# A change to a kernel

A Trainium2 kernel in raw Bass. Each change is traced through the code before it is run; then its result is given, and at the end why.

## The inputs

From the reference program:

~~~python
kernel_name = 'mk_decoder_preln_d2_seqx_r4_db0a2b'
~~~

The reference program's inputs, by name, type and shape:

~~~text
x: float32 [16, 112, 256]
ctx_1024: float32 [16, 375, 256]
mask_Bx1xSxS2_if1: int32 [16, 1, 112, 375]
mask_Bx1xSxS2_bk0: bool [16, 1, 112, 375]
L0_attn_qkv_w: float32 [3072, 256]
L0_attn_z_w: float32 [1024, 256]
L0_attn_b_w: float32 [8, 256]
L0_attn_a_w: float32 [8, 256]
L0_attn_conv_w: float32 [3072, 1, 4]
L0_attn_dt_bias: float32 [8]
L0_attn_A_log: float32 [8]
L0_attn_norm_w: float32 [128]
L0_attn_out_w: float32 [256, 1024]
L0_xattn_Wv: float32 [256, 256]
L0_xattn_Wk: float32 [256, 256]
L0_xattn_Wq: float32 [256, 256]
L0_xattn_Wo: float32 [256, 256]
L0_xattn_bo: float32 [256]
L0_ffn_gate_w: float32 [8, 256]
L0_ffn_gate_b: float32 [8]
L0_ffn_expert_w: float32 [8, 256, 256]
L0_ffn_expert_b: float32 [8, 256]
L1_attn_Wq: float32 [256, 256]
L1_attn_Wk: float32 [256, 256]
L1_attn_Wv: float32 [256, 256]
L1_xattn_Wq: float32 [256, 256]
L1_xattn_bq: float32 [256]
L1_xattn_Wk: float32 [256, 256]
L1_xattn_bk: float32 [256]
L1_xattn_Wv: float32 [256, 256]
L1_xattn_bv: float32 [256]
L1_xattn_Wo: float32 [256, 256]
L1_xattn_bo: float32 [256]
L1_ffn_w1_w: float32 [1024, 256]
L1_ffn_w1_s: float32 [1024]
L1_ffn_w2_w: float32 [1024, 256]
L1_ffn_w2_s: float32 [1024]
L1_ffn_h1_w: float32 [1024, 1024]
L1_ffn_h1_s: float32 [1024]
L1_ffn_h2_w: float32 [1024, 1024]
L1_ffn_h2_s: float32 [1024]
L1_ffn_w3_w: float32 [256, 1024]
L1_ffn_w3_s: float32 [256]
~~~

## The kernel

This version passes the check below. Parts that the changes do not touch are left out, as marked.

~~~python
from contextlib import ExitStack
import numpy as np
import concourse.bass as bass
from concourse import mybir
F32 = mybir.dt.float32
BF16 = mybir.dt.bfloat16
I32 = mybir.dt.int32
U8 = mybir.dt.uint8
ACT = mybir.ActivationFunctionType
ALU = mybir.AluOpType
AXX = mybir.AxisListType.X
B, T, D = 16, 112, 256
S2 = 375
KD = D // 128
# ... lines 15 to 19 left out
XH, XD = 16, 16
CK = 125
NC = S2 // CK
EXPERTS = 8
HID = 1024
HT = HID // 128
# ... lines 26 to 31 stand in the diff
PAIRS = T // PAIR
HALF = BLOCK // 2
NEAR, MID, FAR = PAIR, 2 * PAIR, 3 * PAIR
# ... lines 35 to 41 left out
w_first kq_w0 kq_w1 vz_w0 vz_w1 w_moe w_x1 w_ffn x_in0 x_in1 x_in2 x_in3 c_ident c_ba c_gdn setup_dve setup_act setup_pool out_done hidden_w0 hidden_w1
ln ln_rstd xn lnT lnT_act lnT_dve
# ... lines 44 to 51 stand in the diff
w12 silu h0 h12 combined mixed gelu y_ps y ffn_x
"""
# ... lines 54 to 63 left out
def heads_of(ap):
    return ap.rearrange("p (h t) -> p h t", h=XH)
def memory(nc, ctx):
    k = Box()
    def sb(name, shape, dt=F32):
        return ctx.enter_context(nc.sbuf_tensor(name, shape, dt))
    k.x = sb("x", [T, B, D])
    k.ident = sb("ident", [128, 128])
# ... lines 72 to 76 left out
    kq_w = sb("kq_w", [128, 2, 2 * KD * 128])
# ... lines 78 to 89 left out
    k.k_bias = sb("k_bias", [128, 4])
    k.q_bias = sb("q_bias", [128, 4])
    k.c_var = sb("c_var", [T, 1])
    k.c_rstd = sb("c_rstd", [T, 1])
# ... lines 94 to 109 left out
    k.xT = sb("xT", [128, KD, GT])
# ... lines 111 to 117 left out
    k.ps = ctx.enter_context(nc.psum_tensor("ps", [128, 8, 512], F32))
    late = k.hw[1][:, :, :].rearrange("p a b -> p (a b)")
# ... lines 120 to 133 left out
    k.M = [four(w) for w in (k.big_a[0:T, 4, 0:G * FAR], spare[:, 2 * G * DK:2 * G * DK + G * FAR])]
    k.R = [p3(k.big_a[0:T, 6, :]), p3(k.big_b[0:T, 7, :])]
    at = 2 * G * DK + G * FAR
    k.A, k.A_less = four(spare[:, at:at + G * MID]), four(spare[:, at + G * MID:at + G * FAR])
# ... lines 138 to 142 left out
    at, pieces = 0, []
# ... lines 144 to 152 left out
    k.kq_w, k.vz_w = ([w[:, p, :].rearrange("p (n k c) -> p n k c", n=2, k=KD) for p in range(2)] for w in (kq_w, vz_w))
# ... lines 154 to 157 left out
    taken = [0, 0]
    def room(n, where, dt=F32, parts=128):
        words = n if dt == F32 or dt == I32 else (n + 1) // 2
        words += words % 2
        at = taken[where]
        taken[where] += words
        assert taken[where] <= HT * HID
        t = (late, late1)[where][0:parts, at:at + words]
# ... lines 166 to 185 stand in the diff
    k.onT = k.big_b[:, 2, 0:KD * T]
    k.gateT = k.big_a[0:EXPERTS, 0, :]
    k.moe_xT = [k.big_a[:, 5:7, :], k.big_a[:, 1:3, :]]
    k.v_attn = k.big_a[0:T, 0:3, :].rearrange("p a b -> p (a b)")[:, 0:G * D].rearrange("p (g d) -> p g d", g=G)
# ... lines 190 to 202 left out
    k.S2, k.S3, k.S4 = [], [], []
# ... lines 204 to 214 left out
        ins = dve.bn_stats(k.stats[:, j, :], k.x[:, first + j, :])
# ... lines 216 to 218 left out
        ins = dve.bn_aggr(k.mean_var[:, j, :], k.stats[:, j, :])
# ... lines 220 to 225 left out
        ins = dve.tensor_scalar(k.xn[:, j, :], k.x[:, first + j, :], k.mean_var[:, j, 0:1], k.rstd[:, j:j + 1],
                                ALU.subtract, ALU.mult)
# ... lines 228 to 237 left out
        ins = pe.transpose(k.ps[:, bank, j * T:(j + 1) * T], k.xn[:, j, c * 128:(c + 1) * 128], k.ident[0:T, 0:T])
# ... lines 239 to 265 left out
        ins = dve.bn_stats(stats[:, q, :], k.x[:, q, :])
# ... lines 267 to 269 left out
        ins = dve.bn_aggr(mean_var[:, q, :], stats[:, q, :])
    ins.then_inc(s["ln"], 1)
    dve.wait_ge(s["ln"], nth(g, 3, 1))
    at = slice(G * g, G * g + G)
# ... lines 274 to 281 left out
        ins = dve.tensor_scalar(start_xn(k, g)[:, j, :], k.x[:, q, :], mean_var[:, q, 0:1], rstd[:, q:q + 1],
                                ALU.subtract, ALU.mult)
    ins.then_inc(s["xn"], 1)
def start_dve_gate_in(dve, k, s):
    (y, t1, t2, bb), _, _, _, _ = start_tiles(k)
# ... lines 287 to 290 left out
        at = slice(G * g, G * g + G)
        dve.tensor_tensor(y[:, at, :], ba[:, :, HEADS:], k.dt_bias[:, :].unsqueeze(1).to_broadcast([T, G, HEADS]), ALU.add)
        ins = dve.tensor_copy(bb[:, at, :], ba[:, :, 0:HEADS])
    ins.then_inc(s["ba_in"], 1)
def start_dve_gate_out(dve, k, s):
    (y, t1, t2, bb), _, _, _, _ = start_tiles(k)
# ... lines 297 to 303 left out
    (y, t1, t2, bb), _, _, _, _ = start_tiles(k)
# ... lines 305 to 320 left out
    at = slice(G * g, G * g + G)
# ... lines 322 to 338 left out
        ins = pe.matmul(k.ps[0:16, gate_bank(g), 0:GT], k.ba_w[:, c, :], k.gdn_xT[:, g, c, :], start=(c == 0), stop=(c == KD - 1))
# ... lines 340 to 343 left out
        ins = pe.transpose(k.ps[0:T, gate_bank(g), GT + j * 16:GT + (j + 1) * 16], k.gate_cols[g % 2][:, PER_SEQ[j]], k.ident[0:16, 0:16])
# ... lines 345 to 355 left out
    (y, t1, t2, bb), _, _, _, _ = start_tiles(k)
# ... lines 357 to 359 left out
    act.activation(t1, t1, ACT.Exp, scale=-1.0).then_inc(s["soft_plus"], 1)
    act.activation(bb, bb, ACT.Exp, scale=-1.0).then_inc(s["soft_plus"], 1)
# ... lines 362 to 367 left out
def is_unit(u):
    return 0 <= u < UNITS
# ... lines 370 to 402 left out
def join_halves(dve, k, s, h, part):
    first = SMALL_DONE * h + 2 * HALF - 3 + 2 * part
    N = k.NI[:, 0:BLOCK * BLOCK].rearrange("p (m t) -> p t m", m=BLOCK)
# ... lines 406 to 409 left out
    if part == 0:
        rows, cols, to = inverse[:, 0:HALF, 0:HALF], N[:, HALF:, 0:HALF], between
    else:
        rows, cols, to = between, inverse[:, HALF:, HALF:].rearrange("p n t -> p t n"), inverse[:, 0:HALF, HALF:]
# ... lines 414 to 447 left out
def gdn_pe(pe, k, s):
    ps = k.ps
# ... lines 450 to 479 left out
    def values(f, slot):
        h, g = f // NG, f % NG
        if slot == 6:
            pe.wait_ge(s[f"vz_w{h % 2}"], 16 * (h // 2 + 1))
            if f:
                pe.wait_ge(s["W0"], f)
            else:
                pe.wait_ge(s["ba_in"], 1)
            project(k.vz_w[h % 2][:, V_], k.gdn_xT[:, g], 3, "proj_vz")
        elif slot == 8:
            if is_late(f - 1):
                pe.wait_ge(s["N0"], UNITS)
                pe.wait_ge(s["sz"], f)
            elif f >= 2:
                pe.wait_ge(s["gdn_x"], f - 1)
            project(k.vz_w[h % 2][:, Z_], k.gdn_xT[:, g], gate_z_bank(f), "proj_vz")
        elif slot == 13:
            pe.wait_ge(s["conv_v"], nth(f, 3, 2))
            for j, c in enumerate(PER_SEQ):
                ins = pe.transpose(ps[0:T, 3, j * DK:(j + 1) * DK], k.vT[:, c], k.ident[:, :])
            ins.then_inc(s["vtok"], 1)
    def solve(u, part):
        h, g = u // NG, u % NG
        M, R = k.M[u % 2], k.R[u % 2]
        if part == "M":
            pe.wait_ge(s["N0"], u + 1)
            pe.wait_ge(s[f"dn_in{h % 2}"], 192 * (h // 2 + 1))
            if is_late(u):
                pe.wait_ge(s["QG"], UNITS)
                pe.wait_ge(s["M"], u)
            elif u:
                pe.wait_ge(s["R_sum"], u)
            for j, c in enumerate(PER_SEQ):
                ins = pe.matmul(ps[0:T, matrix_bank(u), j * FAR:(j + 1) * FAR], k.N0[u % RINGS][:, c],
                                k.Dn[h % 2][:, g * G + j, 0:FAR], start=True, stop=True)
            ins.then_inc(s["M_ps"], 1)
        elif part == "R":
            pe.wait_ge(s["QG"], max(u + 1, AHEAD))
            if u:
                pe.wait_ge(s["R"], u)
            for j, c in enumerate(PER_SEQ):
                ins = pe.matmul(ps[0:T, 7, c], k.Dn[h % 2][:, g * G + j, :], k.QG[u % RINGS][:, c], start=True, stop=True)
            ins.then_inc(s["R_ps"], 1)
        elif part == "Y1":
            pe.wait_ge(s["M"], u + 1)
            pe.wait_ge(s["R"], u + 1)
            for j in range(G):
                ins = pe.matmul(ps[0:FAR, 5, j * FAR:(j + 1) * FAR], M[:, j, :], R[:, j, NEAR:], start=(j == 0), stop=True,
                                skip_group_check=True)
            ins.then_inc(s["Y1"], 1)
        elif part == "Y2":
            pe.wait_ge(s["A"], u + 1)
            for j in range(G):
                ins = pe.matmul(ps[0:MID, 5, j * FAR + NEAR:(j + 1) * FAR], M[0:FAR, j, 0:MID], k.A[0:FAR, j, :],
                                start=False, stop=True, skip_group_check=True)
            ins.then_inc(s["Y2"], 1)
        elif part == "Y3":
            pe.wait_ge(s["less"], u + 1)
            for j in range(G):
                ins = pe.matmul(ps[0:NEAR, 5, j * FAR + MID:(j + 1) * FAR], M[0:FAR, j, 0:NEAR], k.A_less[0:FAR, j, :],
                                start=False, stop=True, skip_group_check=True)
            ins.then_inc(s["Y3"], 1)
# ... lines 542 to 550 left out
    def tail(u, slot):
        if slot == 2:
            pe.wait_ge(s["On"], u + 1)
            pe.wait_ge(s["sz"], min(u + 2, UNITS))
            if is_late(u):
                pe.wait_ge(s["gdn_x"], u)
            for j in range(G):
                ins = pe.transpose(ps[:, 4, j * T:(j + 1) * T], k.On[:, j * DK:(j + 1) * DK], k.ident[0:T, 0:T])
            ins.then_inc(s["oT"], 1)
        elif slot == 4:
            pe.wait_ge(s["gated"], u + 1)
            if u:
                pe.wait_ge(s["gdn_x"], u)
            else:
                pe.wait_ge(s["w_first"], W_FIRST)
            for j in range(G):
                ins = pe.matmul(ps[0:T, out_banks(u)[j // 2], (j % 2) * D:(j % 2 + 1) * D], k.oT[:, j * T:(j + 1) * T],
                                k.gdn_out_w[:, u // NG, :], start=True, stop=True)
                if u == UNITS - 1 and j == 1:
                    ins.then_inc(s["out"], 1)
            ins.then_inc(s["out"], 1)
# ... lines 572 to 608 left out
    for u in range(UNITS - AHEAD):
# ... lines 610 to 625 left out
        solve(u + 1, "R")
        values(u + 1, 13)
    for u in range(UNITS - AHEAD, UNITS):
# ... lines 629 to 643 stand in the diff
            solve(u + 1, "R")
        out_of(u)
        if more:
# ... lines 647 to 654 left out
def gdn_act(act, k, s):
    ps = k.ps
# ... lines 657 to 671 left out
    def values(f, slot):
        h = f // NG
        if slot == 6:
            act.wait_ge(s["proj_vz"], 2 * f + 1)
            act.activation(k.vT, ps[:, 3, 0:GT], ACT.Copy, scale=k.taps[:, h, 2, TAPS - 1:TAPS]).then_inc(s["tap_v"], 1)
        elif slot == 8:
            act.wait_ge(s["proj_vz"], 2 * f + 2)
            act.activation(k.zT, ps[:, gate_z_bank(f), 0:GT], ACT.Tanh, scale=0.5).then_inc(s["tanh"], 1)
        elif slot == 13:
            act.wait_ge(s["vtok"], f + 1)
            if f >= 2:
                act.wait_ge(s["O"], f - 1)
            act.activation(k.W0[f % 2], ps[0:T, 3, 0:G * DK], ACT.Copy).then_inc(s["W0"], 1)
    def solve(u, part):
        if part == "R":
            act.wait_ge(s["R_ps"], u + 1)
            if u >= 2:
                act.wait_ge(s["O"], u - 1)
            act.activation(k.R[u % 2], p3(ps[0:T, 7, 0:GT]), ACT.Copy).then_inc(s["R"], 1)
        elif part == "A":
            act.wait_ge(s["Y1"], u + 1)
            if u:
                act.wait_ge(s["less"], u)
            act.activation(k.A[0:FAR], four(ps[0:FAR, 5, 0:G * FAR])[:, :, NEAR:], ACT.Copy).then_inc(s["A"], 1)
# ... lines 696 to 740 left out
    for u in range(UNITS - AHEAD):
# ... lines 742 to 748 left out
        values(u + 1, 6)
        squares(u)
        values(u + 1, 8)
# ... lines 752 to 763 stand in the diff
    squares(UNITS - 1)
# ... lines 765 to 769 left out
def gdn_dve(dve, k, s):
    ps = k.ps
    def other_taps(h, n, bank, dst, tapped, done, at):
        dve.wait_ge(s[tapped[0]], tapped[1])
        for i in range(1, TAPS):
            dve.scalar_tensor_tensor(p3(dst)[:, :, i:], p3(ps[:, bank, 0:GT])[:, :, 0:T - i],
                                     k.taps[:, h, n, TAPS - 1 - i:TAPS - i], p3(dst)[:, :, i:], ALU.mult, ALU.add).then_inc(s[done], 1)
# ... lines 777 to 800 left out
    def values(f, slot):
        h = f // NG
        if slot == 7:
            other_taps(h, 2, 3, k.vT, ("tap_v", f + 1), "conv_v", 3 * f)
        elif slot == 9:
            dve.wait_ge(s["tanh"], f + 1)
            if is_late(f - 1):
                dve.wait_ge(s["gated"], f - 1)
            dve.scalar_tensor_tensor(k.sz[f % 2], k.zT, 1.0, ps[:, gate_z_bank(f), 0:GT], ALU.add, ALU.mult).then_inc(s["sz"], 1)
    def solve(u, part):
        y_ps = four(ps[0:FAR, 5, 0:G * FAR])
        if part == "M":
            dve.wait_ge(s["M_ps"], u + 1)
            if u >= 2:
                dve.wait_ge(s["Y3"], u - 1)
            dve.tensor_tensor(k.M[u % 2], four(ps[0:T, matrix_bank(u), 0:G * FAR]),
                              k.off_blocks[:, 0:FAR].unsqueeze(1).to_broadcast([T, G, FAR]), ALU.mult).then_inc(s["M"], 1)
        elif part == "less":
            dve.wait_ge(s["Y2"], u + 1)
            if u:
                dve.wait_ge(s["Y3"], u)
            dve.tensor_tensor(k.A_less[0:FAR], y_ps[:, :, MID:], k.A[0:FAR, :, NEAR:], ALU.subtract).then_inc(s["less"], 1)
        elif part == "R":
            dve.wait_ge(s["Y3"], u + 1)
            R = k.R[u % 2][0:FAR, :, NEAR:]
            dve.tensor_tensor(R, R, y_ps, ALU.add).then_inc(s["R_sum"], 1)
    def tail(u, slot):
        g = u % NG
        if slot == 3:
            dve.wait_ge(s["oT"], u + 1)
            if u == 0:
                dve.wait_ge(s["setup_dve"], 1)
            dve.scalar_tensor_tensor(k.oT, ps[:, 4, 0:GT], k.norm_w[:, 0:1], k.sz[u % 2], ALU.mult, ALU.mult).then_inc(s["gated"], 1)
        elif slot == 5:
            dve.wait_ge(s["out"], u + 1)
            for n in range(G // 2):
                xs = k.x[:, g * G + 2 * n:g * G + 2 * n + 2, :]
                if u == UNITS - 1 and n == 1:
                    dve.wait_ge(s["out"], u + 2)
                ins = dve.tensor_tensor(xs, xs, two(ps[0:T, out_banks(u)[n], :]), ALU.add)
            ins.then_inc(s["gdn_x"], 1)
    def rows(h, ts):
# ... lines 843 to 876 left out
            dve.tensor_scalar(k.norm_w[:, :], k.norm_w[:, :], -0.5, None, ALU.mult).then_inc(s["setup_dve"], 1)
# ... lines 878 to 910 left out
    for u in range(UNITS - AHEAD, UNITS):
        more = is_unit(u + 1)
        h4, h3, h2 = head_due(u, 4), head_due(u, 3), head_due(u, 2)
        if h4 is not None:
            rows(h4, range(1, 4))
        if h3 is not None:
            rows(h3, range(7, HALF + 2))
# ... lines 918 to 932 stand in the diff
            join(dve, k, s, h2, 3)
        tail(u - 1, 5)
# ... lines 935 to 941 stand in the diff
        h, g = a // NG, a % NG
# ... lines 943 to 946 left out
        pool.tensor_tensor(cum, cum, k.gate_rows[:, 0, h, G * g:G * g + G].unsqueeze(2).to_broadcast([T, G, T]), ALU.add).then_inc(s["logs"], 1)
# ... lines 948 to 991 left out
def gdn_sp(sp, k, s, a):
# ... lines 993 to 1021 left out
        for e, at in enumerate((FIRST, SECOND)):
# ... lines 1023 to 1052 left out
    def weights(name, h):
# ... lines 1054 to 1086 left out
QUADS = 4
RING = 8
POOL_BANKS = 6
LN_NEXT = (LN_MOE, LN_FFN)
def is_sequence(c):
    return 0 <= c < B
def quad_at(step):
    return step // QUADS, step % QUADS
def score_bank(Q, r):
    return (8 * Q + r) % POOL_BANKS
# ... lines 1097 to 1109 stand in the diff
        sp.wait_ge(s["proj_kq"], 2 * UNITS)
        sp.wait_ge(s["proj_vz"], 2 * UNITS)
# ... lines 1112 to 1116 left out
    for seq in range(2 if l == 0 else 0, B):
        sp.wait_ge(s["v_proj"], base + seq - 1)
        cross_in_sp(sp, k, s, a, l, seq)
def cross_head_pe(pe, k, s, l, part):
    ps, w, n = k.ps, k.xw[l], l * B
    if part == 0:
# ... lines 1123 to 1133 stand in the diff
            ins = pe.transpose(ps[:, HEAD_V, c * T:(c + 1) * T], k.c_xn[:, c * 128:(c + 1) * 128], k.ident[0:T, 0:T])
# ... lines 1135 to 1141 stand in the diff
        for m in range(KD):
            for c in range(KD):
                ins = pe.matmul(ps[:, HEAD_Q, m * T:(m + 1) * T], w["q"][:, c, m * 128:(m + 1) * 128], k.xT[:, c, 0:T],
                                start=(c == 0), stop=(c == KD - 1))
        ins.then_inc(s["q_proj"], 1)
def cross_head_act(act, k, s, l, part):
    n = l * B
    if part == 0:
# ... lines 1150 to 1152 left out
        if l:
            act.wait_ge(s["k_bias"], 1)
        cross_keys_act(act, k, s, l, 0, 0, HEAD_K)
# ... lines 1156 to 1162 stand in the diff
        cross_queries_act(act, k, s, l, 0, HEAD_Q)
def cross_norm_act(act, k, s, l, seq, bank):
    n = l * B + seq
    act.wait_ge(s["xnT"], n + 1)
    act.activation(k.xT[:, :, 0:T], k.ps[:, bank, 0:KD * T].rearrange("p (k t) -> p k t", k=KD), ACT.Copy).then_inc(s["xT"], 1)
def cross_keys_act(act, k, s, l, seq, m, bank):
    n = l * B + seq
    act.wait_ge(s["k_proj"], 2 * n + m + 1)
    if n >= 2:
        act.wait_ge(s["ST"], XH * (n - 1))
# ... lines 1173 to 1176 left out
def cross_queries_act(act, k, s, l, seq, bank):
# ... lines 1178 to 1191 left out
    ins.then_inc(s["qz"], 1)
def cross_head_dve(dve, k, s, l, part):
    if part == 0 and l == 0:
        dve.wait_ge(s["w_first"], W_FIRST)
        dve.wait_ge(s["gdn_x"], UNITS - NG + 1)
        cross_norm_dve(dve, k, s, 0, 0, 0)
        dve.wait_ge(s["R_ps"], UNITS)
# ... lines 1199 to 1207 stand in the diff
        cross_norm_dve(dve, k, s, 1, 0, 0)
        for m in range(KD):
            for z in range(2):
                at = slice(2 * m + z, 2 * m + z + 1)
                dve.tensor_scalar(k.k_bias[:, at], k.xb_col[:, 1, m:m + 1], k.k_keep[:, z:z + 1], k.k_keep[:, 2 + z:3 + z],
                                  ALU.mult, ALU.add)
# ... lines 1214 to 1233 stand in the diff
        if n:
            dve.wait_ge(s["c_xn"], n)
        dve.bn_stats(k.stats[:, 0, :], k.x[:, seq, :]).then_inc(s["c_ln"], 1)
        dve.wait_ge(s["c_ln"], 3 * n + 1)
        dve.bn_aggr(k.mean_var[:, 0, :], k.stats[:, 0, :]).then_inc(s["c_ln"], 1)
        dve.wait_ge(s["c_ln"], 3 * n + 2)
        dve.tensor_scalar(k.c_var[:, :], k.mean_var[:, 0, 1:2], 1e-5, None, ALU.add).then_inc(s["c_ln"], 1)
    else:
        dve.wait_ge(s["c_rstd"], n + 1)
        if n:
            dve.wait_ge(s["xnT"], n)
        dve.tensor_scalar(k.c_xn, k.x[:, seq, :], k.mean_var[:, 0, 0:1], k.c_rstd[:, :], ALU.subtract, ALU.mult).then_inc(s["c_xn"], 1)
# ... lines 1246 to 1248 left out
    pool.tensor_tensor(k.c_rstd[:, :], k.c_var[:, :], k.minus_half[:, 0:1], ALU.pow).then_inc(s["c_rstd"], 1)
def cross_pe(pe, k, s, l):
    ps, w, base = k.ps, k.xw[l], l * B
    last = QUADS * (base + B) - 1
    def scores(seq, q):
        n, m, z = base + seq, q // 2, q % 2
        Q = 4 * n + q
        if q == 0:
            pe.wait_ge(s["k_sb"], 4 * n + 2)
            pe.wait_ge(s["qz"], n + 1)
            if n == B:
                pe.wait_ge(s["V"], 2 * n + 1)
        elif q == 1:
            pe.wait_ge(s["V"], 2 * n + 1)
            if n == B:
                pe.wait_ge(s["attn_x"], 2 * NG)
        elif q == 2:
# ... lines 1266 to 1272 stand in the diff
            if r < 2 and Q:
                pe.wait_ge(s["max"], 4 * Q - 1 + r)
            elif r >= 2 and Q >= 2:
                pe.wait_ge(s["exp"], 4 * Q - 9 + r)
            rows = slice(32 * r, 32 * r + 32)
            pe.matmul(ps[0:T, score_bank(Q, r), 0:S2], k.Qz[n % 2][rows, z, m, :], k.Kx[n % 2][rows, z, m, :],
                      start=True, stop=True).then_inc(s["S"], 1)
    def maxima(seq, q):
        Q = 4 * (base + seq) + q
        pe.wait_ge(s["max"], 4 * Q + 4)
        if Q:
            pe.wait_ge(s["exp"], 4 * Q - 1)
        pe.transpose(ps[:, turned_bank(Q, 0), NC * T:(NC + 1) * T], k.neg_max[:, q % 2, :], k.ident[0:T, 0:T]).then_inc(s["max_T"], 1)
    def turned(seq, q):
        n, m, z = base + seq, q // 2, q % 2
        Q = 4 * n + q
# ... lines 1289 to 1293 left out
        for c in range(NC):
            for r in range(4):
                rows = slice(32 * r, 32 * r + 32)
                ins = pe.matmul(ps[0:CK, turned_bank(Q, r), c * T:(c + 1) * T], k.Kx[n % 2][rows, z, m, c * CK:(c + 1) * CK],
                                k.Qx[Q % 2][rows, :], start=True, stop=True)
                if c == NC - 1:
                    ins.then_inc(s["ST"], 1)
    def apply(seq, q):
        n = base + seq
        Q = 4 * n + q
        pe.wait_ge(s["weights0"], Q + 1)
        pe.wait_ge(s["weights"], 3 * (Q + 1))
        if q == 0:
            pe.wait_ge(s["V"], 2 * (n + 1))
# ... lines 1308 to 1321 stand in the diff
            pe.wait_ge(s[f"ctx{n % 2}"], 16 * (n // 2 + 1))
            pe.wait_ge(s["qz"], n + 1)
# ... lines 1324 to 1339 stand in the diff
        pe.wait_ge(s["c_xn"], n + 1)
        for c in range(KD):
# ... lines 1342 to 1355 stand in the diff
                          start=(c == 0), stop=(c == KD - 1))
        values(n, 2, KD * T).then_inc(s["q_proj"], 1)
    def values_01(seq):
        n = base + seq
        if seq:
            pe.wait_ge(s["k_sb"], 4 * n + 4)
# ... lines 1362 to 1364 left out
        values(n, 1, D).then_inc(s["v_proj"], 1)
# ... lines 1366 to 1388 left out
    def output_back(seq):
        n = base + seq
        pe.wait_ge(s["on"], n + 1)
        if seq == B - 2:
            pe.wait_ge(s["lnT_dve"], (LN_MOE + 1, LN_FFN + KD)[l])
        for c in range(KD):
            ins = pe.transpose(ps[:, 7, c * T:(c + 1) * T], k.on[:, c * 128:(c + 1) * 128], k.ident[0:T, 0:T])
        ins.then_inc(s["onT_ps"], 1)
    def output(seq):
        n = base + seq
        pe.wait_ge(s["onT"], n + 1)
        if is_sequence(seq + 2):
            pe.wait_ge(s["k_sb"], 4 * n + 12)
        for c in range(KD):
            ins = pe.matmul(ps[0:T, 7, 0:D], k.onT[:, c * T:(c + 1) * T], w["o"][:, c, :],
                            start=(c == 0), stop=(c == KD - 1))
        ins.then_inc(s["o_proj"], 1)
    def early(seq, q):
# ... lines 1407 to 1415 left out
        elif (seq, q) == (B - 1, 2):
            pe.wait_ge(s["V"], 2 * (n + 1))
            ln_pe_half(pe, k, s, LN_NEXT[l], 0, 7)
        elif (seq, q) == (B - 1, 3):
            pe.wait_ge(s["on"], n)
            ln_pe_half(pe, k, s, LN_NEXT[l], 1, 7)
        elif l == 0 and (seq, q) == (B, 0):
            pe.wait_ge(s["w_moe"], 64)
# ... lines 1424 to 1447 stand in the diff
        ago, a_q = quad_at(step - 2)
# ... lines 1449 to 1486 left out
def cross_act(act, k, s, l):
    ps, base = k.ps, l * B
# ... lines 1489 to 1527 stand in the diff
                    act.wait_ge(s["o_proj"], n - 1)
                if l == 0:
                    ins = act.activation(k.onT, ps[:, 7, 0:KD * T], ACT.Copy)
# ... lines 1531 to 1535 left out
    for step in range((B + 1) * QUADS + 1):
        seq, q = quad_at(step)
        before, b_q = quad_at(step - 1)
# ... lines 1539 to 1546 left out
        elif q == 2:
            if is_sequence(seq - 1):
# ... lines 1549 to 1551 left out
                act.activation(k.oa, ps[:, 6, 0:GT], ACT.Copy).then_inc(s["oa"], 1)
# ... lines 1553 to 1558 left out
            elif l and seq == B:
# ... lines 1560 to 1567 stand in the diff
        middle(seq, q)
        if is_sequence(before):
            weights(before, b_q, 3)
        if l == 0 and (seq, q) == (B, 0):
            gating_act(act, k, s, 0, 9)
def cross_dve(dve, k, s, l):
    ps, base = k.ps, l * B
    def maximum(seq, q, r):
        n = base + seq
        Q = 4 * n + q
        if q == 0 and r == 0:
            dve.wait_ge(s["mask"], n + 1)
# ... lines 1580 to 1583 left out
        dve.wait_ge(s["S"], 4 * Q + r + 1)
        at = 32 * r + (XD if q % 2 == 0 else 0)
        dve.tensor_tensor_reduce(k.masked[r % 2], ps[0:T, score_bank(Q, r), 0:S2], k.mask_add[n % 2], -1.0, 3.0e38, ALU.add, ALU.min,
                                 k.neg_max[:, q % 2, at:at + 1]).then_inc(s["max"], 1)
    def less_maximum(seq, q):
        n, m, z = base + seq, q // 2, q % 2
        Q = 4 * n + q
        dve.wait_ge(s["max_T"], Q + 1)
        if Q >= 2:
            dve.wait_ge(s["ST"], 4 * (Q - 1))
        dve.tensor_tensor(k.Qx[Q % 2], k.Qz[n % 2][:, z, m, :], ps[:, turned_bank(Q, 0), NC * T:(NC + 1) * T], ALU.add).then_inc(s["qx"], 1)
    def weights(seq, q):
# ... lines 1596 to 1605 stand in the diff
        dve.wait_ge(s["c_oT"], n + 1)
        dve.reciprocal(k.inv, o_ps[:, :, XD]).then_inc(s["inv"], 1)
        dve.wait_ge(s["inv"], n + 1)
        if n:
            dve.wait_ge(s["onT_ps"], n)
        dve.tensor_tensor(heads_of(k.on), o_ps[:, :, 0:XD], k.inv.unsqueeze(2).to_broadcast([T, XH, XD]),
                          ALU.mult).then_inc(s["on"], 1)
    def add_output(seq):
# ... lines 1614 to 1616 left out
        dve.tensor_tensor(k.x[:, seq, :], k.x[:, seq, :], ps[0:T, 7, 0:D], ALU.add).then_inc(s["c_x"], 1)
    for step in range((B + 1) * QUADS + 1):
        seq, q = quad_at(step)
        before, b_q = quad_at(step - 1)
# ... lines 1621 to 1632 left out
        if l and (seq, q) in ((B - 1, 2), (B - 1, 3)):
# ... lines 1634 to 1641 left out
            maximum(seq, q, 3)
# ... lines 1643 to 1651 stand in the diff
            elif (seq, q) == (B - 1, 1):
# ... lines 1653 to 1682 left out
def cross_pool(pool, k, s, l):
    base = l * B
    def weights(seq, q, r):
# ... lines 1686 to 1698 stand in the diff
    def add_bias(seq):
        pool.wait_ge(s["c_xn"], base + seq + 1)
        pool.tensor_tensor(k.x[:, seq, :], k.x[:, seq, :], k.xb_row[l][0:T, :], ALU.add).then_inc(s["x_bias"], 1)
# ... lines 1702 to 1704 left out
        seq, q = quad_at(step)
        before, b_q = quad_at(step - 1)
# ... lines 1707 to 1726 left out
def gating_pe(pe, k, s, g, piece):
    ps, xT = k.ps, k.moe_xT[g % 2]
# ... lines 1729 to 1753 left out
def expert_pe(pe, k, s, g, n):
    ps, j, e, bank = k.ps, n // 4, 2 * (n % 4), n % 4
# ... lines 1756 to 1758 left out
        ins = pe.matmul(ps[0:T, bank, :], k.moe_xT[g % 2][:, c, j * T:(j + 1) * T], k.expert_w[:, c, e * D:(e + 2) * D],
                        start=(c == 0), stop=(c == KD - 1))
# ... lines 1761 to 1796 left out
    ps = k.ps
# ... lines 1798 to 1846 left out
def expert_dve(dve, k, s, g, n):
    ps, j, e, bank = k.ps, n // 4, 2 * (n % 4), n % 4
# ... lines 1849 to 1885 left out
def attention_pe(pe, k, s):
    ps, q_sb = k.ps, k.big_b
# ... lines 1888 to 1905 left out
    for g in range(NG):
        more = g < NG - 1
# ... lines 1908 to 1943 left out
def attention_act(act, k, s):
    ps, q_sb = k.ps, k.big_b
# ... lines 1946 to 1949 left out
    def values(g):
        act.wait_ge(s["v_ps"], g + 1)
        if g:
            act.wait_ge(s["A_PV"], 2 * g)
        for n in range(G // 2):
            ins = act.activation(k.v_attn[:, 2 * n:2 * n + 2, :], two(ps[0:T, 6 + n, :]), ACT.Copy)
        ins.then_inc(s["v_sb"], 1)
    queries(0)
    values(0)
    for g in range(NG):
        more = g < NG - 1
# ... lines 1961 to 1976 left out
def attention_dve(dve, k, s):
    ps = k.ps
# ... lines 1979 to 1981 left out
    for g in range(NG):
# ... lines 1983 to 1991 left out
        dve.tensor_reduce(mx, k.soft[0:T, :, :], AXX, ALU.max).then_inc(s["A_soft"], 1)
# ... lines 1993 to 1996 left out
        dve.tensor_reduce(tot, k.soft[0:T, :, :], AXX, ALU.add).then_inc(s["A_soft"], 1)
# ... lines 1998 to 2001 left out
        if g == NG - 2:
# ... lines 2003 to 2009 stand in the diff
                dve.wait_ge(s["A_PV"], 2 * g + j // 2 + 1)
            xs = k.x[:, g * G + j, :]
            ins = dve.scalar_tensor_tensor(xs, ps[0:T, j // 2, (j % 2) * D:(j % 2 + 1) * D], tot[:, j:j + 1], xs,
# ... lines 2013 to 2094 left out
    at = 4 * QT * q + 4 * i
# ... lines 2096 to 2107 left out
def ffn_pe(pe, k, s):
    ps = k.ps
# ... lines 2110 to 2112 left out
        at, far = slice(m * 128, (m + 1) * 128), slice((QT + m) * 128, (QT + m + 1) * 128)
# ... lines 2114 to 2122 left out
    def weights(q, p):
# ... lines 2124 to 2211 left out
    ps = k.ps
# ... lines 2213 to 2244 left out
def ffn_dve(dve, k, s):
    ps = k.ps
# ... lines 2247 to 2281 left out
    for g in range(NG):
        q, more = 2 * g + 1, g < NG - 1
# ... lines 2284 to 2325 left out
        at = slice(G * g, G * g + G)
# ... lines 2327 to 2401 left out
def lay_out(i):
    def c(v):
        return np.ascontiguousarray(v)
# ... lines 2405 to 2412 left out
    a = {"x": i["x"]}
# ... lines 2414 to 2419 stand in the diff
    a["block_eye"] = wide(np.eye(BLOCK, dtype=f).reshape(BLOCK * BLOCK), 128)
# ... lines 2421 to 2467 left out
~~~

## The check

Each version is built for the chip and then run in the instruction-level simulator with its race detector on. The run must end, and the outputs must be finite and agree with the reference within bounds. A version can fail by a data race, a semaphore race, a deadlock, NaN or inf, wrong values, a read of memory that it has not written, or a refusal by the build. The simulator fills memory that was never written with NaN and refuses most reads of bytes that still belong to an earlier tile.

## Change 1, to the kernel above

~~~diff
--- before.py
+++ after.py
@@ -26,6 +26,7 @@
 QT = HT // 2
 NT = GT // 2
 NEG = -1.0e30
+EVEN = 1.0e-30
 W_FIRST = 16 * 11
 BLOCK = 14
 PAIR = 2 * BLOCK
@@ -44,8 +45,8 @@
 ba ba_sb ba_t ba_in soft_plus gates
 zeros proj_kq tap_kq conv_kq proj_vz tap_v conv_v cum_ps cum_w cum_in0 cum_in1 logs kk tanh sz gamma gam kq N0 QG vtok W0
 nd_w0 nd_w1 ni_in c_in tri td_w pair_in pair off_w dn_in0 dn_in1 M_ps M R_ps R Y1 A Y2 less Y3 R_sum O squares o_var o_rstd On oT gated out gdn_x
-ctx0 ctx1 mask_in0 mask_in1 k_bias
-c_ln c_rstd c_xn k_proj k_sb xnT xT q_proj qz v_proj V mask mask01 mask_T_ps mask_T S max max_T qx ST
+ctx0 ctx1 ctx_sum mask_in0 mask_in1 k_bias
+c_ln c_rstd c_xn k_proj k_sb xnT xT q_proj qz v_proj V mask mask_W S max max_T qx ST
 exp weights0 weights PV oa c_oT inv on x_bias onT_ps onT o_proj c_x
 logits route ex gateT_ps gateT bias bias_x expert moe_x
 fold qk q_sb v_ps v_sb A_S A_soft A_P A_PT_ps A_PT A_PV attn_x
@@ -166,20 +167,21 @@
         return t[:, 0:n] if dt == F32 else t.bitcast(dt)[:, 0:n]
     raw = [room(S2, 0, I32, T) for _ in range(2)]
     k.mask_raw = [raw, [t.bitcast(U8)[:, 0:S2] for t in raw]]
+    rawT = [room(NC * T, 0, I32, CK) for _ in range(2)]
+    k.maskT_raw = [rawT, [t.bitcast(U8)[:, 0:NC * T] for t in rawT]]
     k.mask_add = [room(S2, 0, parts=T) for _ in range(2)]
     k.Qz = [room(2 * KD * T, 0).rearrange("p (z m t) -> p z m t", z=2, m=KD) for _ in range(2)]
     k.Qx = [room(T, 0) for _ in range(2)]
     k.neg_max = room(2 * 128, 0, parts=T).rearrange("p (z c) -> p z c", z=2)
-    k.mask01 = room(S2, 0, parts=T)
-    k.mask_max = room(2, 0, parts=T)[:, 0:1]
     k.masked = [room(S2, 0, parts=T) for _ in range(2)]
-    k.PTx = [room(NC * T, 0, parts=CK) for _ in range(8)]
-    k.mask_I = [room(NC * T, 0, parts=CK).bitcast(I32) for _ in range(2)]
+    k.PTx = [room(NC * T, 0) for _ in range(8)]
+    k.even = late[96:128, taken[0] - 8 * NC * T:taken[0]]
+    k.mask_W = [room(NC * T, 0, I32, CK) for _ in range(2)]
     k.Kx = [room(2 * KD * S2, 1).rearrange("p (z k t) -> p z k t", z=2, k=KD)]
-    k.Vx = [room(NC * XH * 32, 1, parts=CK).rearrange("p (c h d) -> p c h d", c=NC, h=XH) for _ in range(2)]
+    k.Vx = [room(NC * XH * 32, 1).rearrange("p (c h d) -> p c h d", c=NC, h=XH) for _ in range(2)]
     k.Kx.append(room(2 * KD * S2, 1).rearrange("p (z k t) -> p z k t", z=2, k=KD))
-    k.ctx = [t.rearrange("p (k t) -> p k t", k=KD) for t in (kq_w[:, :, :].rearrange("p a b -> p (a b)")[:, 0:KD * S2],
-                                                             room(KD * S2, 1))]
+    k.ctx = [t.rearrange("p (k t) -> p k t", k=KD) for t in (kq_w[:, :, :].rearrange("p a b -> p (a b)")[:, 0:KD * (S2 + 1)],
+                                                             room(KD * (S2 + 1), 1))]
     k.c_xn = k.xn[:, 2, :]
     k.oa = k.big_b[:, 0, :]
     k.on = k.big_b[0:T, 1, 0:D]
@@ -629,15 +631,16 @@
         more = is_unit(u + 1)
         solve(u, "Y1")
         if more:
+            values(u + 1, 8)
+            solve(u, "Y2")
             values(u + 1, 6)
+            tail(u - 1, 2)
+            solve(u + 1, "M")
         else:
             pe.wait_ge(s["sz"], UNITS)
             cross_head_pe(pe, k, s, 0, 0)
-        tail(u - 1, 2)
-        solve(u, "Y2")
-        if more:
-            values(u + 1, 8)
-            solve(u + 1, "M")
+            solve(u, "Y2")
+            tail(u - 1, 2)
         solve(u, "Y3")
         tail(u - 1, 4)
         if more:
@@ -752,12 +755,11 @@
         solve(u + 1, "R")
         values(u + 1, 13)
     for u in range(UNITS - AHEAD, UNITS):
-        more = is_unit(u + 1)
+        solve(u, "A")
         scale_out(u - 1)
-        solve(u, "A")
-        if more:
+        if is_unit(u + 1):
+            values(u + 1, 8)
             values(u + 1, 6)
-            values(u + 1, 8)
             solve(u + 1, "R")
             squares(u)
             values(u + 1, 13)
@@ -918,15 +920,15 @@
             rows_first(dve, k, s, h3)
         if h2 is not None:
             join(dve, k, s, h2, 1)
+        solve(u, "less")
         tail(u - 1, 3)
-        solve(u, "less")
+        if not more:
+            cross_head_dve(dve, k, s, 0, 0)
+        solve(u, "R")
         if more:
             values(u + 1, 7)
+            solve(u + 1, "M")
             values(u + 1, 9)
-            solve(u + 1, "M")
-        else:
-            cross_head_dve(dve, k, s, 0, 0)
-        solve(u, "R")
         if h4 is not None:
             rows(h4, range(4, 7))
         if h2 is not None:
@@ -935,7 +937,8 @@
     cross_head_dve(dve, k, s, 0, 1)
     for slot in (3, 5):
         if slot == 5:
-            mask_rows(dve, k, s, 0)
+            dve.memset(k.even, EVEN).then_inc(s["setup_dve"], 1)
+            mask_weights(dve, k, s, 0, 0)
         tail(UNITS - 1, slot)
 def gdn_pool(pool, k, s):
     def logs(a):
@@ -1097,13 +1100,16 @@
 def turned_bank(Q, r):
     return (8 * Q + 12 + r) % POOL_BANKS
 HEAD_K, HEAD_Q, HEAD_V = 2, 3, 5
-HEAD_K2, HEAD_MASK = (1, 7), (5, 6)
+HEAD_K2 = (1, 7)
 def cross_in_sp(sp, k, s, a, l, seq):
     n = l * B + seq
-    sp.dma_start(k.ctx[n % 2], a["ctxT"][seq]).then_inc(s[f"ctx{n % 2}"], 16)
+    sp.dma_start(k.ctx[n % 2][:, :, 0:S2], a["ctxT"][seq]).then_inc(s[f"ctx{n % 2}"], 16)
     if n >= 2:
         sp.wait_ge(s["mask"], n - 1)
     sp.dma_start(k.mask_raw[l][n % 2], a[f"mask{l}"][seq]).then_inc(s[f"mask_in{n % 2}"], 16)
+    if n >= 2:
+        sp.wait_ge(s["mask_W"], n - 1)
+    sp.dma_start(k.maskT_raw[l][n % 2], a[f"maskT{l}"][seq]).then_inc(s[f"mask_in{n % 2}"], 16)
 def cross_sp(sp, k, s, a, l):
     base = l * B
     if l == 0:
@@ -1123,11 +1129,12 @@
         pe.wait_ge(s[("w_first", "w_x1")[l]], (W_FIRST, 96)[l])
         pe.wait_ge(s[f"ctx{n % 2}"], 16 * (n // 2 + 1))
         for c in range(KD):
-            ins = pe.matmul(ps[:, HEAD_K, 0:S2], w["k"][:, c, 0:128], k.ctx[n % 2][:, c, :], start=(c == 0), stop=(c == KD - 1))
+            ins = pe.matmul(ps[:, HEAD_K, 0:S2], w["k"][:, c, 0:128], k.ctx[n % 2][:, c, 0:S2], start=(c == 0), stop=(c == KD - 1))
         ins.then_inc(s["k_proj"], 1)
     elif part == 1:
+        pe.wait_ge(s["ctx_sum"], n + 1)
         for c in range(KD):
-            pe.matmul(ps[0:CK, HEAD_V, KD * T:KD * T + D], k.ctx[n % 2][:, c, 2 * CK:3 * CK], w["v"][:, c, :],
+            pe.matmul(ps[0:CK + 1, HEAD_V, KD * T:KD * T + D], k.ctx[n % 2][:, c, 2 * CK:], w["v"][:, c, :],
                       start=(c == 0), stop=(c == KD - 1))
         pe.wait_ge(s["c_xn"], n + 1)
         for c in range(KD):
@@ -1135,7 +1142,7 @@
         ins.then_inc(s["xnT"], 1)
     elif part == 3:
         for c in range(KD):
-            ins = pe.matmul(ps[:, HEAD_K2[l], 0:S2], w["k"][:, c, 128:256], k.ctx[n % 2][:, c, :], start=(c == 0), stop=(c == KD - 1))
+            ins = pe.matmul(ps[:, HEAD_K2[l], 0:S2], w["k"][:, c, 128:256], k.ctx[n % 2][:, c, 0:S2], start=(c == 0), stop=(c == KD - 1))
         ins.then_inc(s["k_proj"], 1)
     else:
         pe.wait_ge(s["xT"], n + 1)
@@ -1156,7 +1163,7 @@
     elif part == 1:
         cross_norm_act(act, k, s, l, 0, HEAD_V)
     elif part == 2:
-        act.activation(k.Vx[n % 2][:, 2, :, 0:XD], heads_of(k.ps[0:CK, HEAD_V, KD * T:KD * T + D]), ACT.Copy).then_inc(s["V"], 1)
+        act.activation(k.Vx[n % 2][0:CK + 1, 2, :, 0:XD], heads_of(k.ps[0:CK + 1, HEAD_V, KD * T:KD * T + D]), ACT.Copy).then_inc(s["V"], 1)
     elif part == 3:
         cross_keys_act(act, k, s, l, 0, 1, HEAD_K2[l])
     else:
@@ -1199,9 +1206,11 @@
         dve.wait_ge(s["proj_vz"], 2 * UNITS)
         dve.memset(k.neg_max, 0.0)
         for p in range(2):
-            ins = dve.memset(k.Vx[p][:, :, :, XD:], 1.0)
+            dve.memset(k.Vx[p][96:, :, :, XD:], float(S2)).then_inc(s["setup_dve"], 1)
+            dve.wait_ge(s["setup_dve"], 2 + p)
+            ins = dve.memset(k.Vx[p][0:CK, :, :, XD:], 1.0)
         ins.then_inc(s["setup_dve"], 1)
-        dve.wait_ge(s["setup_dve"], 2)
+        dve.wait_ge(s["setup_dve"], 4)
     elif part == 0:
         dve.wait_ge(s["w_x1"], 96)
         dve.wait_ge(s["attn_x"], 2)
@@ -1214,20 +1223,20 @@
                 ins = dve.tensor_scalar(k.q_bias[:, at], k.xb_col[:, 0, m:m + 1], k.q_keep[:, 2 + z:3 + z], None, ALU.mult)
         ins.then_inc(s["k_bias"], 1)
     else:
+        context_sum(dve, k, s, l * B)
         if l:
             dve.wait_ge(s["lnT"], nth(LN_ATTN + NG - 1, KD, KD - 1))
         cross_norm_dve(dve, k, s, l, 0, 1)
-def mask_rows(dve, k, s, n):
-    mask_rows_max(dve, k, s, n)
-    mask_rows_kept(dve, k, s, n)
-def mask_rows_max(dve, k, s, n):
-    dve.wait_ge(s["mask"], n + 1)
-    dve.tensor_reduce(k.mask_max, k.mask_add[n % 2], AXX, ALU.max).then_inc(s["mask01"], 1)
-def mask_rows_kept(dve, k, s, n):
-    dve.wait_ge(s["mask01"], 2 * n + 1)
-    if n:
-        dve.wait_ge(s["mask_T_ps"], 2 * n)
-    dve.tensor_scalar(k.mask01, k.mask_add[n % 2], k.mask_max, None, ALU.is_ge).then_inc(s["mask01"], 1)
+def mask_weights(dve, k, s, l, seq):
+    n = l * B + seq
+    dve.wait_ge(s[f"mask_in{n % 2}"], 32 * (n // 2 + 1))
+    if n >= 2:
+        dve.wait_ge(s["weights"], 3 * QUADS * (n - 1))
+        dve.wait_ge(s["weights0"], QUADS * (n - 1))
+    dve.tensor_scalar(k.mask_W[n % 2], k.maskT_raw[l][n % 2], 0.0, None, ALU.not_equal).then_inc(s["mask_W"], 1)
+def context_sum(dve, k, s, n):
+    dve.wait_ge(s[f"ctx{n % 2}"], 16 * (n // 2 + 1))
+    dve.tensor_reduce(k.ctx[n % 2][:, :, S2:], k.ctx[n % 2][:, :, 0:S2], AXX, ALU.add).then_inc(s["ctx_sum"], 1)
 def cross_norm_dve(dve, k, s, l, seq, part):
     n = l * B + seq
     if part == 0:
@@ -1266,7 +1275,6 @@
             pe.wait_ge(s["k_sb"], 4 * n + 4)
         if seq == 0 and q == 1:
             pe.wait_ge(s["k_sb"], 4 * n + 4)
-            pe.wait_ge(s["mask_T"], 2 * n + 2)
         for r in range(4):
             if Q == 0 and r == 1:
                 pe.wait_ge(s["k_sb"], 4)
@@ -1308,14 +1316,15 @@
             if n:
                 pe.wait_ge(s["oa"], n)
         for c in range(NC):
+            rows = CK + c // 2
             for r in range(4):
-                ins = pe.matmul(ps[32 * r:32 * r + 32, 6, q * T:(q + 1) * T], k.Vx[n % 2][:, c, 4 * q + r, :],
-                                k.PTx[(4 * Q + r) % RING][:, c * T:(c + 1) * T], start=(c == 0), stop=(c == NC - 1))
+                ins = pe.matmul(ps[32 * r:32 * r + 32, 6, q * T:(q + 1) * T], k.Vx[n % 2][0:rows, c, 4 * q + r, :],
+                                k.PTx[(4 * Q + r) % RING][0:rows, c * T:(c + 1) * T], start=(c == 0), stop=(c == NC - 1))
         ins.then_inc(s["PV"], 1)
     def keys(seq, m):
         n = base + seq
         if m and seq:
-            pe.wait_ge(s["mask_T"], 2 * n + 2)
+            pe.wait_ge(s["k_sb"], 4 * n + 2)
             if seq >= 2:
                 pe.wait_ge(s["onT"], n - 1)
         elif not m:
@@ -1324,16 +1333,10 @@
             pe.wait_ge(s["V"], 2 * n + 1)
             if seq >= 2:
                 pe.wait_ge(s["on"], n - 1)
-            mask_turn(n, (0,), S2)
         for c in range(KD):
-            ins = pe.matmul(ps[:, 7, 0:S2], w["k"][:, c, m * 128:(m + 1) * 128], k.ctx[n % 2][:, c, :],
+            ins = pe.matmul(ps[:, 7, 0:S2], w["k"][:, c, m * 128:(m + 1) * 128], k.ctx[n % 2][:, c, 0:S2],
                             start=(c == 0), stop=(c == KD - 1))
         ins.then_inc(s["k_proj"], 1)
-    def mask_turn(n, chunks, at, bank=7):
-        pe.wait_ge(s["mask01"], 2 * n + 2)
-        for i, c in enumerate(chunks):
-            ins = pe.transpose(ps[0:CK, bank, at + i * T:at + (i + 1) * T], k.mask01[:, c * CK:(c + 1) * CK], k.ident[0:T, 0:T])
-        ins.then_inc(s["mask_T_ps"], 1 if len(chunks) < NC else 2)
     def norm_turn(seq):
         n = base + seq
         pe.wait_ge(s["V"], 2 * n)
@@ -1342,14 +1345,15 @@
             ins = pe.transpose(ps[:, 7, c * T:(c + 1) * T], k.c_xn[:, c * 128:(c + 1) * 128], k.ident[0:T, 0:T])
         ins.then_inc(s["xnT"], 1)
     def values(n, c, at):
+        rows = CK + c // 2
         for i in range(KD):
-            ins = pe.matmul(ps[0:CK, 7, at:at + D], k.ctx[n % 2][:, i, c * CK:(c + 1) * CK],
+            ins = pe.matmul(ps[0:rows, 7, at:at + D], k.ctx[n % 2][:, i, c * CK:c * CK + rows],
                             w["v"][:, i, :], start=(i == 0), stop=(i == KD - 1))
         return ins
     def queries(seq):
         n = base + seq
         pe.wait_ge(s["xT"], n + 1)
-        pe.wait_ge(s[f"ctx{n % 2}"], 16 * (n // 2 + 1))
+        pe.wait_ge(s["ctx_sum"], n + 1)
         for m in range(KD):
             for c in range(KD):
                 pe.matmul(ps[:, 7, m * T:(m + 1) * T], w["q"][:, c, m * 128:(m + 1) * 128], k.xT[:, c, 0:T],
@@ -1424,24 +1428,16 @@
             gating_pe(pe, k, s, 0, 4)
     def late(seq, q):
         n = base + seq
-        if q == 0:
-            if is_sequence(seq - 2):
-                output(seq - 2)
-            elif seq == 0:
-                pe.wait_ge(s["V"], 2 * n + 1)
-                mask_turn(n, (0, 1, 2), 0, HEAD_MASK[l])
+        if q == 0 and is_sequence(seq - 2):
+            output(seq - 2)
         elif q == 1 and is_sequence(seq + 1):
             norm_turn(seq + 1)
         elif q == 2 and is_sequence(seq - 1):
             output_turn(seq - 1)
-        elif q == 3:
+        elif q == 3 and is_sequence(seq - 1):
             if is_sequence(seq + 1):
-                pe.wait_ge(s["mask_T"], 2 * (n + 1) + 1)
-                if is_sequence(seq - 1):
-                    pe.wait_ge(s["on"], n)
-                mask_turn(n + 1, (1, 2), KD * T)
-            if is_sequence(seq - 1):
-                output_back(seq - 1)
+                pe.wait_ge(s["k_sb"], 4 * n + 6)
+            output_back(seq - 1)
     for step in range((B + 1) * QUADS + 1):
         seq, q = quad_at(step)
         before, b_q = quad_at(step - 1)
@@ -1489,39 +1485,27 @@
     def weights(seq, q, r):
         Q = 4 * (base + seq) + q
         act.wait_ge(s["ST"], 4 * Q + r + 1)
+        if Q == 0 and r == 0:
+            act.wait_ge(s["setup_dve"], 5)
         if Q >= 2:
             act.wait_ge(s["PV"], Q - 1)
-        act.activation(k.PTx[(4 * Q + r) % RING], ps[0:CK, turned_bank(Q, r), 0:NC * T], ACT.Exp).then_inc(s["exp"], 1)
-    def mask_copy(n, chunks, at, bank=7):
-        if n >= 2:
-            act.wait_ge(s["weights"], 3 * QUADS * (n - 1))
-            act.wait_ge(s["weights0"], QUADS * (n - 1))
-        act.activation(k.mask_I[n % 2][:, chunks[0] * T:(chunks[-1] + 1) * T], ps[0:CK, bank, at:at + len(chunks) * T],
-                       ACT.Copy).then_inc(s["mask_T"], 1 if len(chunks) < NC else 2)
+        act.activation(k.PTx[(4 * Q + r) % RING][0:CK], ps[0:CK, turned_bank(Q, r), 0:NC * T], ACT.Exp).then_inc(s["exp"], 1)
     def queries(seq):
         n = base + seq
         cross_queries_act(act, k, s, l, seq, 7)
         if n >= 2:
             act.wait_ge(s["PV"], 4 * (n - 1))
-        act.activation(k.Vx[n % 2][:, 2, :, 0:XD], heads_of(ps[0:CK, 7, KD * T:KD * T + D]), ACT.Copy).then_inc(s["V"], 1)
+        act.activation(k.Vx[n % 2][0:CK + 1, 2, :, 0:XD], heads_of(ps[0:CK + 1, 7, KD * T:KD * T + D]), ACT.Copy).then_inc(s["V"], 1)
     def values_01(seq):
         n = base + seq
         act.wait_ge(s["v_proj"], n + 1)
-        act.activation(k.Vx[n % 2][:, 0:2, :, 0:XD], ps[0:CK, 7, :].rearrange("p (c h d) -> p c h d", c=2, h=XH),
+        act.activation(k.Vx[n % 2][0:CK, 0:2, :, 0:XD], ps[0:CK, 7, :].rearrange("p (c h d) -> p c h d", c=2, h=XH),
                        ACT.Copy).then_inc(s["V"], 1)
     def middle(seq, q):
         n = base + seq
-        if q == 0 and seq == 0:
-            act.wait_ge(s["mask_T_ps"], 2 * n + 2)
-            mask_copy(n, (0, 1, 2), 0, HEAD_MASK[l])
-        elif q == 1 and is_sequence(seq + 1):
+        if q == 1 and is_sequence(seq + 1):
             cross_norm_act(act, k, s, l, seq + 1, 7)
         elif q == 3:
-            if is_sequence(seq + 1):
-                act.wait_ge(s["mask_T_ps"], 2 * n + 4)
-                if is_sequence(seq - 1):
-                    act.wait_ge(s["onT_ps"], n)
-                mask_copy(n + 1, (1, 2), KD * T)
             if is_sequence(seq - 1):
                 act.wait_ge(s["onT_ps"], n)
                 if n >= 2:
@@ -1560,8 +1544,6 @@
                 ffn_act_gate(act, k, s, 0, 1)
         elif q == 3 and is_sequence(seq + 1):
             cross_keys_act(act, k, s, l, seq + 1, 0, 7)
-            act.wait_ge(s["mask_T_ps"], 2 * n + 3)
-            mask_copy(n + 1, (0,), S2)
         if is_sequence(before):
             for r in range(3):
                 weights(before, b_q, r)
@@ -1596,10 +1578,10 @@
         n = base + seq
         Q = 4 * n + q
         if q == 0:
-            dve.wait_ge(s["mask_T"], 2 * n + 2)
+            dve.wait_ge(s["mask_W"], n + 1)
         dve.wait_ge(s["exp"], 4 * Q + 4)
-        P = k.PTx[(4 * Q + 3) % RING]
-        dve.tensor_tensor(P, P, k.mask_I[n % 2], ALU.min).then_inc(s["weights0"], 1)
+        P = k.PTx[(4 * Q + 3) % RING][0:CK]
+        dve.tensor_tensor(P, P, k.mask_W[n % 2], ALU.min).then_inc(s["weights0"], 1)
     def normalize(seq):
         n = base + seq
         o_ps = heads_of(ps[0:T, 7, :])
@@ -1643,9 +1625,9 @@
         if step == 0:
             cross_norm_dve(dve, k, s, l, 1, 0)
         if q == 1 and is_sequence(seq + 1):
-            mask_rows_max(dve, k, s, base + seq + 1)
+            context_sum(dve, k, s, base + seq + 1)
         elif q == 2 and is_sequence(seq + 1):
-            mask_rows_kept(dve, k, s, base + seq + 1)
+            mask_weights(dve, k, s, l, seq + 1)
         if l == 0:
             if (seq, q) == (B - 1, 0):
                 gating_dve(dve, k, s, 0, 0)
@@ -1686,13 +1668,13 @@
         n = base + seq
         Q = 4 * n + q
         if q == 0 and r == 0:
-            pool.wait_ge(s["mask_T"], 2 * n + 2)
+            pool.wait_ge(s["mask_W"], n + 1)
         pool.wait_ge(s["exp"], 4 * Q + r + 1)
-        P = k.PTx[(4 * Q + r) % RING]
-        pool.tensor_tensor(P.bitcast(I32), P.bitcast(I32), k.mask_I[n % 2], ALU.mult).then_inc(s["weights"], 1)
+        P = k.PTx[(4 * Q + r) % RING][0:CK]
+        pool.tensor_tensor(P.bitcast(I32), P.bitcast(I32), k.mask_W[n % 2], ALU.mult).then_inc(s["weights"], 1)
     def mask(seq):
         n = base + seq
-        pool.wait_ge(s[f"mask_in{n % 2}"], 16 * (n // 2 + 1))
+        pool.wait_ge(s[f"mask_in{n % 2}"], 32 * (n // 2 + 1))
         if n >= 2:
             pool.wait_ge(s["max"], XH * (n - 1))
         pool.tensor_scalar(k.mask_add[n % 2], k.mask_raw[l][n % 2], 0.0, NEG, ALU.is_equal, ALU.mult).then_inc(s["mask"], 1)
@@ -2003,7 +1985,7 @@
             cross_head_dve(dve, k, s, 1, 0)
             cross_head_dve(dve, k, s, 1, 1)
         if g == NG - 1:
-            mask_rows(dve, k, s, B)
+            mask_weights(dve, k, s, 1, 0)
         dve.wait_ge(s["A_soft"], nth(g, 5, 4))
         for j in range(G):
             if j % 2 == 0:
@@ -2414,6 +2396,8 @@
     a["ctxT"] = c(i["ctx_1024"].transpose(0, 2, 1).reshape(B, KD, 128, S2).transpose(0, 2, 1, 3))
     a["mask0"] = c(i["mask_Bx1xSxS2_if1"][:, 0])
     a["mask1"] = c(i["mask_Bx1xSxS2_bk0"][:, 0])
+    for l in range(2):
+        a[f"maskT{l}"] = c(a[f"mask{l}"].transpose(0, 2, 1).reshape(B, NC, CK, T).transpose(0, 2, 1, 3).reshape(B, CK, NC * T))
     a["ident"] = np.eye(128, dtype=f)
     a["upto"] = (t[:, None] <= t[None, :]).astype(f)
     a["off_blocks"] = (t[:, None] // PAIR > t[None, :] // PAIR).astype(f)
~~~

### Trace

1. The diff in order.
- `EVEN = 1.0e-30` is new. Semaphores `ctx_sum` and `mask_W` replace `mask01`, `mask_T_ps` and `mask_T`.
- Memory: `maskT_raw` is added. `PTx` and `Vx` grow from 125 to 128 partitions. `even` aliases `PTx` on partitions 96-127. `mask_I` becomes `mask_W`, and the `ctx` rows become 376 wide.
- The late GDN units are reordered on PE, ACT and DVE (banks 3, 4, 5, z and matrix).
- After them come the `even` memset and `mask_weights`.
- `cross_in_sp` gets a second mask DMA.
- The head and `values` use 126 rows of chunk 2 and wait on `ctx_sum`.
- `Vx` gets new memsets and `setup_dve` counts.
- The mask transposes and their waits go from PE and ACT.
- `apply` contracts 126 rows in chunk 2.
- DVE and Pool weights use `mask_W`. Pool waits for 32 per mask.
- The host gains `maskT0` and `maskT1`.

2. Space.
- Region 0 in words: raw 752, rawT 672, mask_add 752, Qz 896, Qx 224, neg_max 256, masked 752, PTx 2688, mask_W 672. The sum is 7664, under 8192.
- `even` is taken right after PTx, so it spans words 4304 to 6992, exactly the eight tiles.
- Region 1: 1500 + 3072 + 1500 + 752 = 6824. `ctx[0]` needs 752 of 1024 words. All fit.

3. Does the late reorder deadlock or mismatch `proj_vz`?
- For f = u+1, PE issues Z and then V. ACT first waits `2 * f + 2`, so both are done, and its later wait for `2 * f + 1` is already met.
- PE Z waits `sz` >= f, given by DVE `values(u, 9)` one iteration earlier. PE V waits `W0` >= f, given by ACT `values(u, 13)`.
- Y2 waits `A`, which is now ACT's first action. `less` follows Y2, and `tail(u-1, 3)` waits the `oT` that PE issues after V.
- DVE R waits Y3. Before Y3 PE passes `solve(u+1, "M")`, whose late branch waits `M` >= u+1, already given. No cycle appears.

4. Do buffers collide in that reorder?
- `zT` is overwritten only after PE Z waited `sz` >= f. `sz[f % 2]` is guarded by `gated` >= f-1.
- `tail(u-1, 2)` writes bank 4 after Z(u+1) was issued, while its `sz` wait covers only unit u. This is safe if the late z bank is not 4. The late branch waits `N0` >= UNITS instead of `gdn_x`, which points to another bank, but `gate_z_bank` is left out.
- At u = UNITS-1, PE waits `sz` >= UNITS before the head writes bank 2, as before.

5. `setup_dve`.
- `norm_w` gives 1. The two 375.0 memsets give 2 and 3, each awaited before the overlapping 1.0 memset. The last 1.0 memset gives 4, and `even` gives 5.
- ACT waits 5 before the first exp. PE reads PTx row 125 only after weights that follow that exp. Every count agrees.

6. Row 125, chunk 2.
- `rows = CK + c // 2` gives 125, 125, 126. PTx row 125 is 1e-30. ACT writes `Vx[0:126, 2, :, 0:XD]`, and its tail column holds 375.
- Chunk 2 of the context is columns 250 to 376, the last holding the sum. So the row adds 1e-30 × sum(V) over 1e-30 × 375.
- A fully masked query gets the uniform mean. Its exp may be inf; on the chip Pool multiplies the bit pattern by integer 0 and DVE takes min with 0, both giving 0. Other queries see a negligible term. The values that PE then reads are finite.

7. `ctx_sum`.
- n = 0 runs in head part 1, n = 1 at step (0, 1), n = 16 in the layer 1 head, so the counts stay n+1.
- `context_sum` reads `[128, 2, 375]` into `[128, 2, 1]`, all SBUF. The next DMA into the buffer waits `v_proj`, behind PE's reads of chunk 2, and that read waited `ctx_sum`. Closed.

8. Mask DMAs.
- Both increment `mask_in{n%2}`, 32 per sequence. Can increments of n+2 meet a wait for n? The raw DMA of n+2 waits `mask` >= n+1, after Pool saw the full 32. DVE's wait is then already satisfied.
- The transposed DMA waits `mask_W` >= n-1, so the overwritten rawT is read.
- The host transpose gives row s within the chunk and column c*T+t, matching PTx. The bitcast to U8 serves layer 1.

9. `mask_W` reuse. `mask_weights` for seq+1 at q = 2 waits `weights` >= 12(n-1), issued in step (seq, 0), and `weights0` >= 4(n-1), issued in step (seq, 1). In layer 1, n = 16 waits 180, which layer 0 supplies. No cycle.

10. Removed bank 7 waits.
- `keys(n, 1)` now waits `k_sb` >= 4n+2, the copy of m = 0. `output_back` waits 4n+6, the copy of `keys(seq+1, 0)`. `onT` and `on` still guard the output phases.
- At seq = 1 nothing lies between m = 0 and m = 1 in bank 7.

11. Start banks.
- Q = 1 scores use banks 2 to 5. Bank 5 held V and the norm transpose, and `V` >= 2n+1 is kept. Layer 1 starts at 512 % 6 = 2 and its q = 0 also waits V.
- Bank 6 is first written by `apply`, after `weights0`, so DVE's earlier tail reads are ordered.

12. Persistence and aliasing.
- `even` and the Vx tails are set once, yet layer 1 needs them. `neg_max` (late) and the Vx ones already had to survive between layers, but PTx rows 125-127 did not. Exp, Pool and DVE now write only 0:125.
- Other tiles in `late`, including GDN pieces live during the early maskT DMA or the `even` memset, are left out. No printed line shows a clash.

13. Forecast. No fault follows from the printed lines. The riskiest new access is PE's read of PTx row 125, closed by the `even` memset and ACT's wait for `setup_dve` >= 5. The residual risk is hidden aliasing in `late`, giving a race or wrong values. A pass is expected.

Verdict before the run: it passes the check (chance of passing: 75 in 100).

### Result

The version passed the check. It also gave the right result on a Trainium2 chip.

## Why change 1 passed

A near version deadlocked:

~~~text
DeadlockException: Deadlock detected!
simulate(): machine quiescent with 13 timeline(s) still parked — deadlock:
  Core 0: DVE waits for an instruction of its own.
  Core 0: DVE is stuck at I-17421 (TensorScalarPtr, kernel.py:811): s_gated (Sem182) is 23 and must be >= 24. DVE I-17423 (TensorScalarPtr, kernel.py:835) would add 1, but comes 1 instruction after this wait, on the same engine; 8 more instructions would add to it.
[cut]
~~~

From that version to this one:

~~~diff
--- before.py
+++ after.py
@@ -922,14 +922,12 @@
             join(dve, k, s, h2, 1)
         solve(u, "less")
-        if more:
-            values(u + 1, 9)
         tail(u - 1, 3)
-        if more:
-            values(u + 1, 7)
-        else:
+        if not more:
             cross_head_dve(dve, k, s, 0, 0)
         solve(u, "R")
         if more:
+            values(u + 1, 7)
             solve(u + 1, "M")
+            values(u + 1, 9)
         if h4 is not None:
             rows(h4, range(4, 7))
~~~

The place most likely to break is the DVE order in the late units. In `values(f, 9)` with f = u+1, the line `dve.wait_ge(s["gated"], f - 1)` asks for `gated` >= u. The u-th increment comes from `tail(u - 1, 3)` on the same engine. The order is needed: that tail reads `k.sz[(u - 1) % 2]`, the slot `values(u + 1, 9)` overwrites.

The near version issued `values(u + 1, 9)` before `tail(u - 1, 3)`. Its message shows this at u = 24: `s_gated` is 23 and must be 24, and the DVE instruction that would add 1 stands behind the wait. The rule is the queue order in the Trainium skill's page "PSUM — Partial Sum Buffer": VectorE is strict FIFO, so a wait cannot be met by a later instruction of the same queue. The message confirms it.

This version runs `less`, `tail(u - 1, 3)`, `R`, `values(u + 1, 7)`, `M`, then `values(u + 1, 9)`, so `gated` can reach u first. The tail itself waits `oT`, which PE issues after V of u+1. PE's Z before that waits `sz` >= u+1, given by the previous iteration's `values(u, 9)`. No wait here points forward. The run and the chip both passed.

The trace in hindsight. The forecast was right. Steps 3 and 4 decided it, but only in part: step 3 declared no cycle without testing the `gated` wait, and step 4 named "guarded by `gated` >= f-1" as protection without checking that `tail(u - 1, 3)`, its producer, comes earlier on DVE. Both conclusions hold. Step 4 rested on the left-out `gate_z_bank`, and step 12 on unprinted tiles in `late`. The passing run settles both for the simulator, and the chip run gave the right result too.

To carry over. When a change reorders software-pipelined calls on one in-order engine, find for each wait its last required increment, and if it comes from the same queue, check that it is issued before the wait.
